# A change to a kernel

A Trainium2 kernel in raw Bass. Each change is traced through the code before it is run; then its result is given, and at the end why.

## The inputs

From the reference program:

~~~python
kernel_name = 'mk_adj_preln_d2_adj_r2_81eb5b'
_drawn_inputs = setup_inputs
def setup_inputs(seed: int=0):
    np.random.seed(seed)
    _w = jnp.asarray
    def _rec_inputs():
        import jax
        import jax.numpy as jnp
        _gk = jax.random.key(seed)
        x = -0.0005207 + 1.001 * jax.random.normal(jax.random.fold_in(_gk, 1), (8192, 128), jnp.float32)
        _w = (1.0 + jnp.arange(8192, dtype=jnp.float32)) ** (-0.5)
        _w = _w / _w.mean()
        _pij = jnp.clip(0.000488281 * _w[:, None] * _w[None, :], 0.0, 1.0)
        _a = jax.random.uniform(jax.random.fold_in(_gk, 2), (8192, 8192)) < _pij
        adj = _a.astype(jnp.int32)
        return (x, adj)
    x, adj = _rec_inputs()
    def _L0_gnn_setup():
        import jax, jax.numpy as jnp
        import numpy as np
        N = 4096
        D_IN = 128
        D_OUT = 128
        NEG_INF = -9000000000000000.0
        key = jax.random.key(seed)
        k1, k2, k3, k4 = jax.random.split(key, 4)
        node_features = jax.random.normal(k1, (N, D_IN), dtype=jnp.float32)
        adjacency_matrix = jax.random.randint(k2, (N, N), 0, 2, dtype=jnp.int32)
        W = jax.random.normal(k3, (D_OUT, D_IN), dtype=jnp.float32) / np.sqrt(D_IN)
        b_W = jnp.zeros((D_OUT,), dtype=jnp.float32)
        a_vec = jax.random.normal(k4, (2 * D_OUT,), dtype=jnp.float32) / np.sqrt(2 * D_OUT)
        b_a = jnp.zeros((1,), dtype=jnp.float32)
        return {'node_features': node_features, 'adjacency_matrix': adjacency_matrix, 'W': W, 'b_W': b_W, 'a_vec': a_vec, 'b_a': b_a}
    _L0_gnn_all = _L0_gnn_setup()
    _L0_gnn_in = {k: v for k, v in _L0_gnn_all.items() if k in ('W', 'b_W', 'a_vec', 'b_a')}
    del _L0_gnn_all
    def _L1_gnn_setup():
        import jax, jax.numpy as jnp
        import numpy as np
        N, F_IN, F_OUT = (4096, 128, 128)
        ALPHA = 0.2
        NEG = -9000000000000000.0
        key = jax.random.key(seed)
        k1, k2, k3, k4, k5 = jax.random.split(key, 5)
        h = jax.random.normal(k1, (N, F_IN), dtype=jnp.float32)
        adj = jax.random.randint(k2, (N, N), 0, 2, dtype=jnp.int32)
        W_w = jax.random.normal(k3, (F_IN, F_OUT), dtype=jnp.float32) / np.sqrt(F_IN)
        W_b = jax.random.normal(k4, (F_OUT,), dtype=jnp.float32) * 0.01
        a = jax.random.normal(k5, (2 * F_OUT, 1), dtype=jnp.float32) / np.sqrt(2 * F_OUT)
        return {'h': h, 'adj': adj, 'W_w': W_w, 'W_b': W_b, 'a': a}
    _L1_gnn_all = _L1_gnn_setup()
    _L1_gnn_in = {k: v for k, v in _L1_gnn_all.items() if k in ('W_w', 'W_b', 'a')}
    del _L1_gnn_all
    return {'x': x, 'adj': adj, 'L0_gnn_W': _L0_gnn_in['W'], 'L0_gnn_b_W': _L0_gnn_in['b_W'], 'L0_gnn_a_vec': _L0_gnn_in['a_vec'], 'L0_gnn_b_a': _L0_gnn_in['b_a'], 'L1_gnn_W_w': _L1_gnn_in['W_w'], 'L1_gnn_W_b': _L1_gnn_in['W_b'], 'L1_gnn_a': _L1_gnn_in['a']}
def setup_inputs(seed=0):
    import zlib
    import numpy as np
    out = dict(_drawn_inputs(seed))
    spreads = {'L0_gnn_b_W': (0.0, 0.1)}
    factors = {'L1_gnn_W_b': 6.954}
    for name, (base, spread) in spreads.items():
        noise = np.random.default_rng([zlib.crc32(name.encode()), seed]).standard_normal(out[name].shape)
        drawn = base * np.exp(spread * noise) if base else spread * noise
        out[name] = jnp.asarray(drawn.astype(out[name].dtype))
    for name, factor in factors.items():
        out[name] = (out[name] * factor).astype(out[name].dtype)
    return out
~~~

## The kernel

This version passes the check below. Parts that the changes do not touch are left out, as marked.

~~~python
import concourse.bass as bass
from concourse import mybir
from contextlib import ExitStack
import math
NODES = 8192
DIM = 128
LAYERS = 2
EPS = 1e-5
TILE = 128
TILES = NODES // TILE
ONE, POS_T, NEG_S = DIM, DIM + 1, DIM + 2
EXT = DIM + 3
TABLE = DIM + 2
LEAK = 0.2
NO_EDGE = 9e15
MAX_T, MAX_S, MAX_W, MAX_B = 16.0, 32.0, 1.0, 128.0
LIMITS = [MAX_W, MAX_B, MAX_S, MAX_T]
PLANES = 8
WORDS = NODES // PLANES
BANK = 512
QUARTERS = 4
QCOLS = NODES // QUARTERS
HALVES = 2
HCOLS = NODES // HALVES
ADJ_SLOTS = 4
ROW_C, OFF_C, END_C, SEL_C = 0, 1, 2, 3
EDGES_PER_ROW = 4
MARGIN = 4.0
LIST_SLOTS = 4
WEIGHT_SLOTS = 8
EXT_SLOTS = 4
X_SLOTS = 3
X_GROUP = 4
X_GROUPS = TILES // X_GROUP
NODE_ROUNDS = 7
DENSE_NODES = 4
DENSE_STEPS = TILES // DENSE_NODES
MASK_STEPS = 16
class EdgeList:
    def __init__(self, ident, tile, part, parts, cap, groups, chunks, base):
        self.id, self.tile, self.part, self.parts = ident, tile, part, parts
        self.cap, self.groups, self.chunks, self.base = cap, groups, chunks, base
        self.order = None
        self.first = None
def plan_lists():
    lists, base = [], 0
    for t in range(1, TILES):
        parts = 2 if t < 4 else 1
        cap = 32 if t < 8 else 24 if t < 20 else 16
        groups = 16 if t < 8 else 8
        mean = EDGES_PER_ROW * NODES * (math.sqrt(t + 1) - math.sqrt(t)) / math.sqrt(TILES) / parts
        chunks = math.ceil((mean + MARGIN * math.sqrt(mean)) / TILE)
        for part in range(parts):
            lists.append(EdgeList(len(lists), t, part, parts, cap, groups, chunks, base))
            base += chunks
    return lists, base
LISTS, CHUNKS = plan_lists()
EDGE_SLOTS = 0
for _e in LISTS:
    _e.first, EDGE_SLOTS = EDGE_SLOTS, EDGE_SLOTS + _e.cap
OF_TILE = [[e for e in LISTS if e.tile == t] for t in range(TILES)]
MAX_CHUNKS = max(e.chunks for e in LISTS)
MAX_CAP = max(e.cap for e in LISTS)
MAX_PICKS = max(e.cap * e.chunks for e in LISTS)
class Unit:
    def __init__(self, tile, lists):
        self.tile, self.lists = tile, lists
def plan_rounds():
    heavy, light = list(range(12)), list(range(12, TILES))
    order = light[-10:]
# ... lines 71 to 83 left out
    while waiting:
        budget = min(budget + 7, 14)
        lists = 0
        while waiting and waiting[0].lists[-1].round + 1 < k and lists + len(waiting[0].lists) <= 2:
            u = waiting[0]
            size = sum(e.chunks for e in u.lists)
# ... lines 90 to 94 left out
            lists += len(u.lists)
            sums.setdefault(k, []).append(waiting.pop(0))
        k += 1
    in_order = [Unit(t, OF_TILE[t]) for t in range(1, TILES)]
    in_order.insert(3 * DENSE_STEPS + 2, Unit(0, []))
    return order, extract, in_order, sums, k, first_dense
ORDER, EXTRACT, UNITS, SUMS, ROUNDS, FIRST_DENSE = plan_rounds()
TURN_0 = ORDER.index(0)
SUM_ORDER = [[u for k in range(ROUNDS) for u in SUMS.get(k, [])], UNITS]
FIRST_UNIT = [0, len(UNITS)]
U_OF = [{id(u): n for n, u in enumerate(us)} for us in SUM_ORDER]
FINISHED = [[u.tile for u in us] for us in SUM_ORDER]
F_OF = [{t: n for n, t in enumerate(ts)} for ts in FINISHED]
G_OF = []
# ... lines 109 to 111 left out
GATHERED, SUMMED, _done, _slots = [{}, {}], [{}, {}], 0, [0] * LIST_SLOTS
# ... lines 113 to 119 left out
IN_ORDER = [[e for u in us for e in u.lists] for us in SUM_ORDER]
BY_G = IN_ORDER[0] + IN_ORDER[1]
def packs(k, q):
    steps = MASK_STEPS // QUARTERS - 1
    return QUARTERS * k + q + 1 + (steps * QUARTERS if k > TURN_0 else steps * (q + 1) if k == TURN_0 else 0)
NODES_OF_ROUND = [list(range(TILES * k // NODE_ROUNDS, TILES * (k + 1) // NODE_ROUNDS)) for k in range(NODE_ROUNDS)]
def gat_kernel(nc, x, adj, w_0, b_w_0, a_vec_0, b_a_0, w_1, b_w_1, a_1, out):
    F32, F16, BF16, I8, I32, FP8 = (mybir.dt.float32, mybir.dt.float16, mybir.dt.bfloat16, mybir.dt.int8, mybir.dt.int32,
                                     mybir.dt.float8e4)
    ALU, ACT, AX = mybir.AluOpType, mybir.ActivationFunctionType, mybir.AxisListType
    ds = bass.ds
    table = [nc.dram_tensor(f"node_table_{l}", (NODES, TABLE), F32, kind="Internal").ap() for l in range(LAYERS)]
    st_dram = [nc.dram_tensor(f"t_and_neg_s_{l}", (2, NODES), F32, kind="Internal").ap() for l in range(LAYERS)]
    x1_dram = nc.dram_tensor("x_after_layer_0", (NODES, DIM), F32, kind="Internal").ap()
    with ExitStack() as ctx:
        def sb(name, shape, dt):
            return ctx.enter_context(nc.sbuf_tensor(name, shape, dt))
        def ps(name, cols=BANK):
            return ctx.enter_context(nc.psum_tensor(name, [128, cols], F32))
        def sem(name):
            return ctx.enter_context(nc.semaphore(name))
# ... lines 141 to 144 left out
        gathered = work[:, sign_bytes:sign_bytes + gathered_bytes].bitcast(F32).rearrange("p (s c d) -> p s c d", s=LIST_SLOTS, d=TABLE)
        member = sb("member", [128, CHUNKS * TILE], FP8)
# ... lines 147 to 164 left out
        list_hi = sb("list_hi", [128, 2, SEL_C + MAX_CAP], BF16)
        list_lo = sb("list_lo", [128, 2, SEL_C + MAX_CAP], BF16)
# ... lines 167 to 170 left out
        source = sb("source", [128, CHUNKS], I32)
# ... lines 172 to 179 left out
        weights = sb("weights", [128, WEIGHT_SLOTS, TILE], F32)
# ... lines 181 to 197 left out
        ident = sb("ident", [128, 128], F32)
# ... lines 199 to 201 left out
        before = sb("before", [128, 2, 128], F32)
# ... lines 203 to 230 left out
        ps_list = ps("ps_list")
        ps_s = ps("ps_s")
        acc = [ps(f"acc_{p}") for p in range(2)]
# ... lines 234 to 251 left out
        table_stored = [sem(f"table_stored_{p}") for p in range(EXT_SLOTS)]
        mean_ready, mean_kept, s_ready = sem("mean_ready"), sem("mean_kept"), sem("s_ready")
        rows_gathered = [sem(f"rows_gathered_{p}") for p in range(LIST_SLOTS)]
        s_spread, z_done, leaky_done, prob_done, lone_done, lone_summed, weighted, chunk_summed = \
            sem("s_spread"), sem("z_done"), sem("leaky_done"), sem("prob_done"), sem("lone_done"), sem("lone_summed"), sem("weighted"), \
            sem("chunk_summed")
        rden_done, x_done = sem("rden_done"), sem("x_done")
        x_old_loaded = [sem(f"x_old_loaded_{p}") for p in range(4)]
        x_stored = [sem(f"x_stored_{p}") for p in range(4)]
        broken_known, broken_counted, path_known = sem("broken_known"), sem("broken_counted"), sem("path_known")
        dve_steps = sem("dve_steps")
        N_CONST = 25 + PLANES
        x_src = [x, x1_dram]
        x_dst = [x1_dram, out]
        def tiles_of(units):
            return [u.tile for u in units]
        def lists_of(units):
            return [e for u in units for e in u.lists]
        def finish_index(l, t):
            return TILES * l + F_OF[l][t]
        def node_index(l, t):
            return t if l == 0 else TILES + F_OF[0][t]
        def x_of(m):
            return x_in[:, (m // X_GROUP) % X_SLOTS, m % X_GROUP, :] if m < TILES else x_new[:, (m - TILES) % 4, :]
        def load_x_old(eng, l, t):
            n = finish_index(l, t)
            if n >= 4:
                eng.wait_ge(x_done, n - 3)
            if l:
                m = F_OF[0][t]
                eng.wait_ge(x_stored[m % 4], 16 * (m // 4 + 1))
            eng.dma_start(x_old[:, n % 4, :], x_src[l][t * TILE:(t + 1) * TILE, :]).then_inc(x_old_loaded[n % 4], 16)
        def store_x_new(eng, l, t):
            n = finish_index(l, t)
            eng.wait_ge(x_done, n + 1)
            eng.dma_start(x_dst[l][t * TILE:(t + 1) * TILE, :], x_new[:, n % 4, :]).then_inc(x_stored[n % 4], 16)
        def dense_step_of(k):
            return k - FIRST_DENSE if 0 <= k - FIRST_DENSE < DENSE_STEPS else None
        def dense_bank(m):
            return ps_t if m >= TILES else acc[0]
        def store_table(eng, l, t):
            m = node_index(l, t)
            eng.wait_ge(ext_done, m + 1)
            eng.dma_start(table[l][t * TILE:(t + 1) * TILE, :], ext[:, m % EXT_SLOTS, 0:TABLE]).then_inc(table_stored[m % EXT_SLOTS], 16)
        def wait_table(eng, l):
            for p in range(EXT_SLOTS):
                eng.wait_ge(table_stored[p], 16 * TILES // EXT_SLOTS * (l + 1))
# ... lines 299 to 329 left out
        def _(pool):
            pool.memset(minus_half[:], -0.5).then_inc(constants, 1)
            pool.memset(averager[:], 1.0 / NODES).then_inc(constants, 1)
            pool.memset(ident[:], 0.0).then_inc(constants, 1)
            pool.memset(before[:], 1.0).then_inc(constants, 1)
            pool.memset(mean_row[:, DIM:DIM + 1], 1.0).then_inc(constants, 1)
            pool.memset(list_lo[:, :, ROW_C:ROW_C + 1], 0.0).then_inc(constants, 1)
            pool.wait_ge(constants, 6)
            pool.affine_select(out=ident[:], in_=ident[:], compare_op=ALU.not_equal, fill=1.0, base=0,
# ... lines 339 to 355 left out
                          allow_small_or_imprecise_dtypes=True).then_inc(constants, 1)
            for b in range(PLANES):
                pool.memset(bit_word[:, b:b + 1], WORDS << b).then_inc(constants, 1)
            pool.wait_ge(constants, 16 + PLANES)
            pool.tensor_scalar(word_part[:], count_h[:, 0:WORDS], 1.0 / WORDS, 1.0, ALU.mult, ALU.mult).then_inc(constants, 1)
            pool.tensor_scalar(ident_h[:, 0, :], ident[:], 1.0, 1.0, ALU.mult, ALU.mult).then_inc(constants, 1)
            pool.wait_ge(constants, 18 + PLANES)
            for b in range(1, PLANES):
                pool.tensor_scalar(ident_h[:, b, :], ident[:], float(1 << b), 1.0, ALU.mult, ALU.mult).then_inc(constants, 1)
            nat_v = nat[:].rearrange("p (c t) -> p c t", c=2)
            def power(m):
                pool.wait_ge(var_done, m + 1)
                if m >= 2:
                    pool.wait_ge(ext_done, m - 1)
                pool.tensor_tensor(rstd[:, m % 2, :], var_eps[:, m % 2, :], minus_half[:], ALU.pow).then_inc(rstd_done, 1)
            def node_sums(l, t):
                m = node_index(l, t)
                pool.wait_ge(ext_done, m + 1)
                if m % TILES == 0:
# ... lines 375 to 379 left out
                    pool.wait_ge(summed_h, m)
                    pool.tensor_tensor(h_sum[:], h_sum[:], ext[:, m % EXT_SLOTS, 0:DIM], ALU.add).then_inc(summed_h, 1)
                pool.tensor_copy(nat_v[:, :, t:t + 1], ext[:, m % EXT_SLOTS, POS_T:NEG_S + 1].rearrange("p (c o) -> p c o", o=1)) \
                    .then_inc(st_kept, 1)
            def gather(l, e):
                g = G_OF[l][e.id]
                pool.wait_ge(list_ready, e.order + 1)
                if g >= LIST_SLOTS:
                    pool.wait_ge(chunk_summed, SUMMED[(g - LIST_SLOTS) // len(LISTS)][BY_G[g - LIST_SLOTS].id])
                for c in range(e.chunks):
                    pool.indirect_dma_start(out=gathered[:, g % LIST_SLOTS, c, :], out_offset=None, in_=table[l],
                                            in_offset=bass.IndirectOffsetOnAxis(ap=source[:, e.base + c:e.base + c + 1], axis=0)) \
                        .then_inc(rows_gathered[g % LIST_SLOTS], 16)
            for k in range(ROUNDS + 1):
                if k < NODE_ROUNDS:
                    for m in NODES_OF_ROUND[k]:
                        power(m)
                        if m:
                            node_sums(0, m - 1)
                if k == NODE_ROUNDS:
                    node_sums(0, TILES - 1)
# ... lines 401 to 413 left out
        def _(pe):
            pe.wait_ge(weights_loaded, 7 * 16)
            pe.wait_ge(constants, 7)
            for l in range(LAYERS):
                pe.transpose((ps_t if l else ps_s)[:, 0:128], w_raw[l][:], ident[:]).then_inc(setup_pe, 1)
            pe.wait_ge(setup_dve, LAYERS)
            w_oi = [w_raw[0], w_tr[1]]
            for l in range(LAYERS):
                pe.matmul(ps_h[:, 8 * l:8 * l + 3], w_oi[l][:], id_and_a[l][:, DIM:EXT], start=True, stop=True) \
                  .then_inc(setup_pe, 1)
                pe.matmul(acc[l][:, 0:EXT], b_wide[l], id_and_a[l], start=True, stop=True).then_inc(setup_pe, 1)
            pe.wait_ge(setup_dve, LAYERS + 1)
            pe.wait_ge(constants, N_CONST)
            def pack(k, q):
# ... lines 428 to 438 left out
                for b in range(PLANES // QUARTERS * q, PLANES // QUARTERS * (q + 1)):
                    for h in range(2):
                        first = WORDS * b + BANK * h
                        mm = pe.matmul(packed[:, BANK * h:BANK * (h + 1)], ident_h[:, b, :], sign[:, k % 2, first:first + BANK],
                                       start=False, stop=(b == PLANES - 1), skip_group_check=True)
                mm.then_inc(pack_done, 1)
            def turn_mask(q):
                pe.wait_ge(cast_done, QUARTERS * TURN_0 + q + 1)
                for j in range(MASK_STEPS // QUARTERS * q, MASK_STEPS // QUARTERS * (q + 1)):
# ... lines 448 to 451 left out
                    for c in range(BANK // TILE):
                        first = BANK * j + TILE * c
                        mm = pe.matmul(packed[:, BANK * (j % 2) + TILE * c:BANK * (j % 2) + TILE * (c + 1)],
                                       sign[:, TURN_0 % 2, first:first + TILE], ident_h[:, 0, :], start=True, stop=True,
                                       skip_group_check=True)
                    mm.then_inc(pack_done, 1)
            def pack_or_turn(k, q):
                if k == TURN_0:
                    turn_mask(q)
                elif k < TILES:
                    pack(k, q)
            def spread_s_row(l):
                pe.wait_ge(diag_ready, l + 1)
                if l:
                    pe.wait_ge(x_done, F_OF[0][0] + 1)
                pe.matmul(dense_acc[:, 0:TILE], averager[:], dense_w[:, 0:TILE], start=True, stop=True).then_inc(s_row_spread, 1)
            def dense_sum(l, g):
                n = DENSE_STEPS * l + g
                pe.wait_ge(dense_masked, n + 1)
                if g == 0:
                    pe.wait_ge(s_row_ready, l + 1)
                    if l == 0:
                        pe.wait_ge(ext_done, TILES)
                for c in range(DENSE_NODES):
                    mm = pe.matmul(dense_acc[:, 0:DIM + 1], dense_w[:, TILE * c:TILE * (c + 1)], dense_h[:, n % 2, c, 0:DIM + 1],
                                   start=(g == 0 and c == 0), stop=False, skip_group_check=True)
                mm.then_inc(dense_summed, 1)
            def offsets(e):
                pe.wait_ge(degree_known, e.order + 1)
                if e.order:
                    pe.wait_ge(list_ready, e.order)
                pe.matmul(ps_list[:, 0:1], before[:, 0, :], degree[:, e.id:e.id + 1], start=True, stop=True)
                pe.matmul(ps_list[:, 1:2], before[:, 1, :], degree[:, e.id:e.id + 1], start=True, stop=True).then_inc(offset_ready, 1)
            def turn_list(e):
                pe.wait_ge(split_ready, e.order + 1)
                pe.wait_ge(member_ready, e.order + 1)
                width, p = SEL_C + e.cap, e.order % 2
                for c in range(e.chunks):
                    lhs = member[:, TILE * (e.base + c):TILE * (e.base + c + 1)]
                    pe.matmul(ps_list[:, width * c:width * (c + 1)], lhs, list_hi[:, p, 0:width], start=True, stop=False,
                              skip_group_check=True)
                    mm = pe.matmul(ps_list[:, width * c:width * (c + 1)], lhs, list_lo[:, p, 0:width], start=False, stop=True,
                                   skip_group_check=True)
                mm.then_inc(list_turned, 1)
            def spread_s(l, units):
                lists = lists_of(units)
                if not lists:
                    return
                first = G_OF[l][lists[0].id]
                pe.wait_ge(s_ready, l + 1)
                if first:
                    pe.wait_ge(z_done, first)
                for e in lists:
                    g = G_OF[l][e.id]
                    for c in range(e.chunks):
                        col = MAX_CHUNKS * (g % LIST_SLOTS) + c
                        for part in range(3):
                            mm = pe.matmul(ps_s[:, col:col + 1], member[:, TILE * (e.base + c):TILE * (e.base + c + 1)],
                                           s_parts[:, e.tile, part:part + 1], start=(part == 0), stop=(part == 2), skip_group_check=True)
                    mm.then_inc(s_spread, 1)
            def sum_lone(l, u):
                n = finish_index(l, u.tile)
                pe.wait_ge(lone_done, n + 1)
                pe.wait_ge(mean_kept, l + 1)
                to = acc[n % 2] if u.lists else dense_acc
                return pe.matmul(to[:, 0:DIM + 1], lone[:, n % 2, :], mean_row[:], start=bool(u.lists), stop=not u.lists, skip_group_check=True)
            def sum_unit(l, u):
# ... lines 519 to 522 left out
                if n >= 2:
                    pe.wait_ge(x_done, n - 1)
                if n == 0:
                    pe.wait_ge(ext_done, TILES)
                sum_lone(l, u)
                for e in u.lists:
                    g = G_OF[l][e.id]
                    pe.wait_ge(rows_gathered[g % LIST_SLOTS], 16 * GATHERED[l][e.id])
                    for c in range(e.chunks):
                        w = SUMMED[l][e.id] - e.chunks + c
                        pe.wait_ge(weighted, w + 1)
                        pe.matmul(acc[n % 2][:, 0:DIM + 1], weights[:, w % WEIGHT_SLOTS, :], gathered[:, g % LIST_SLOTS, c, 0:DIM + 1],
                                  start=False, stop=(e is u.lists[-1] and c == e.chunks - 1), skip_group_check=True).then_inc(chunk_summed, 1)
            def turn(m):
                pe.wait_ge(centred_done, m + 1)
                if m >= TILES:
                    pe.wait_ge(mean_kept, 1)
                if m:
                    pe.wait_ge(copied, m)
                if m > TILES:
                    pe.wait_ge(ext_done, m)
                pe.transpose(ps_t[:, 0:DIM], centred[:, m % 2, :], ident[:]).then_inc(turned, 1)
            def project(m):
                pe.wait_ge(copied, m + 1)
                if m:
                    pe.wait_ge(ext_done, m)
                pe.matmul(dense_bank(m)[:, 0:EXT], centred_t[:, m % 2, :], w_ext[m // TILES][:], start=True, stop=True).then_inc(projected, 1)
            def close_nodes(l):
                pe.wait_ge(summed_h, TILES * (l + 1))
                pe.wait_ge(copied, TILES * (l + 1))
                pe.wait_ge(ext_done, TILES * (l + 1))
                pe.matmul(ps_t[:, 0:DIM], averager[:], h_sum[:], start=True, stop=True).then_inc(mean_ready, 1)
# ... lines 555 to 612 left out
        def _(act):
            def cast(k, q):
                n = HALVES * k + q // 2
                act.wait_ge(adj_loaded[n % ADJ_SLOTS], 16 * (n // ADJ_SLOTS + 1))
                if k >= 2:
                    act.wait_ge(pack_done, packs(k - 2, q))
                t, part = ORDER[k], q % 2
                nc.scalar.activation(sign[:, k % 2, QCOLS * q:QCOLS * (q + 1)], adj_sb[:, n % ADJ_SLOTS, QCOLS * part:QCOLS * (part + 1)],
                                     ACT.Relu, saturate=False, accum_out=true_degree[:, QUARTERS * t + q:QUARTERS * t + q + 1]).then_inc(cast_done, 1)
            def keep_mask(j):
                act.wait_ge(pack_done, packs(TURN_0 - 1, QUARTERS - 1) + j + 1)
                nc.scalar.activation(mask_t[:, BANK * j:BANK * (j + 1)], packed[:, BANK * (j % 2):BANK * (j % 2 + 1)], ACT.Sign,
                                     saturate=False, accum_out=mask_degree[:, j:j + 1]).then_inc(mask_kept, 1)
            def load_dense(l, g):
                n = DENSE_STEPS * l + g
                if g == 0:
                    wait_table(act, l)
                if n == 0:
                    act.wait_ge(centred_done, TILES)
                if n >= 2:
                    act.wait_ge(dense_summed, n - 1)
                rows = table[l].rearrange("(t p) d -> p t d", p=TILE)
                act.dma_start(dense_h[:, n % 2, :, :], rows[:, DENSE_NODES * g:DENSE_NODES * (g + 1), :]).then_inc(dense_loaded[n % 2], 16)
            def dense_prob(l, g):
                n = DENSE_STEPS * l + g
                act.wait_ge(dense_leaky, n + 1)
                width = DENSE_NODES * TILE
                nc.scalar.activation(dense_w[:, 0:width], dense_w[:, 0:width], ACT.Exp).then_inc(dense_exp, 1)
            def keep_s_row(l):
                act.wait_ge(s_row_spread, l + 1)
                nc.scalar.copy(s_row[:], dense_acc[:, 0:TILE]).then_inc(s_row_ready, 1)
            def copy_turned(m):
                act.wait_ge(turned, m + 1)
                if m >= 2:
                    act.wait_ge(projected, m - 1)
                nc.scalar.copy(centred_t[:, m % 2, :], ps_t[:, 0:DIM]).then_inc(copied, 1)
            def load_x(g):
                act.wait_ge(centred_done, X_GROUP * (g - X_SLOTS + 1))
                act.dma_start(x_in[:, g % X_SLOTS, :, :], x.rearrange("(t m) d -> m t d", m=TILE)[:, X_GROUP * g:X_GROUP * (g + 1), :]) \
                   .then_inc(x_loaded[g % X_SLOTS], 16)
            def exp(l, e):
                g = G_OF[l][e.id]
                act.wait_ge(leaky_done, g + 1)
                if g >= LIST_SLOTS:
                    act.wait_ge(weighted, SUMMED[(g - LIST_SLOTS) // len(LISTS)][BY_G[g - LIST_SLOTS].id])
                nc.scalar.activation(prob[:, g % LIST_SLOTS, 0:e.chunks], leaky[:, g % LIST_SLOTS, 0:e.chunks], ACT.Exp).then_inc(prob_done, 1)
            def node_0(m):
                if m == 0:
                    copy_turned(0)
                if m + 1 < TILES:
                    copy_turned(m + 1)
                    if (m + 1) % X_GROUP == X_GROUP - 1 and (m + 1) // X_GROUP + X_SLOTS < X_GROUPS:
                        load_x((m + 1) // X_GROUP + X_SLOTS)
                if m:
                    store_table(act, 0, m - 1)
            def cast_ahead(k, q):
                if k + 1 < TILES:
                    cast(k + 1, q)
# ... lines 671 to 685 left out
                def cast_or_keep(q):
                    cast_ahead(k, q)
                    if k == TURN_0:
                        for j in range(MASK_STEPS // QUARTERS * q, MASK_STEPS // QUARTERS * (q + 1)):
                            keep_mask(j)
# ... lines 691 to 723 left out
        def _(dve):
            steps = [0]
            def step(ins):
                steps[0] += 1
                ins.then_inc(dve_steps, 1)
                return steps[0]
            def settle(n=None):
                dve.wait_ge(dve_steps, steps[0] if n is None else n)
            def node_stats(m):
                if m >= TILES:
                    dve.wait_ge(x_done, m - TILES + 1)
                else:
                    dve.wait_ge(x_loaded[(m // X_GROUP) % X_SLOTS], 16 * (m // X_GROUP // X_SLOTS + 1))
                if m >= 2:
                    dve.wait_ge(mean_done, m - 1)
                nc.vector.bn_stats(stats[:, m % 2, :], x_of(m)).then_inc(stats_done, 1)
            def node_mean(m):
                dve.wait_ge(stats_done, m + 1)
                if m >= 2:
                    dve.wait_ge(centred_done, m - 1)
                    dve.wait_ge(var_done, m - 1)
                nc.vector.bn_aggr(mean_var[:, m % 2, :], stats[:, m % 2, :]).then_inc(mean_done, 1)
            def node_centre(m):
                dve.wait_ge(mean_done, m + 1)
                if m >= 2:
                    dve.wait_ge(turned, m - 1)
                nc.vector.tensor_scalar(centred[:, m % 2, :], x_of(m), mean_var[:, m % 2, 0:1], 0.0, ALU.subtract, ALU.max) \
                    .then_inc(centred_done, 1)
                if m >= 2:
                    dve.wait_ge(rstd_done, m - 1)
                nc.vector.tensor_scalar(var_eps[:, m % 2, :], mean_var[:, m % 2, 1:2], EPS, None, ALU.add).then_inc(var_done, 1)
            def node_ext(m):
                dve.wait_ge(projected, m + 1)
                dve.wait_ge(rstd_done, m + 1)
                if m >= EXT_SLOTS:
                    dve.wait_ge(table_stored[m % EXT_SLOTS], 16 * (m // EXT_SLOTS))
                    dve.wait_ge(summed_h, m - EXT_SLOTS + 1)
                    dve.wait_ge(st_kept, m - EXT_SLOTS + 1)
                nc.vector.scalar_tensor_tensor(out=ext[:, m % EXT_SLOTS, :], in0=dense_bank(m)[:, 0:EXT], scalar=rstd[:, m % 2, 0:1],
                                               in1=bias[m // TILES][:], op0=ALU.mult, op1=ALU.add).then_inc(ext_done, 1)
# ... lines 764 to 779 left out
            for l in range(LAYERS):
                dve.wait_ge(setup_pe, l + 1)
                nc.vector.tensor_copy(w_tr[l][:], (ps_t if l else ps_s)[:, 0:128]).then_inc(setup_dve, 1)
            dve.wait_ge(setup_dve, LAYERS)
            step(nc.vector.tensor_copy(w_ext[0][:, 0:DIM], w_tr[0][:]))
            step(nc.vector.tensor_copy(w_ext[1][:, 0:DIM], w_raw[1][:]))
            dve.wait_ge(setup_pe, 3 * LAYERS)
            for l in range(LAYERS):
                step(nc.vector.tensor_copy(w_ext[l][:, DIM:EXT], ps_h[:, 8 * l:8 * l + 3]))
                step(nc.vector.tensor_copy(bias[l][:], acc[l][:, 0:EXT]))
            settle()
            for l in range(LAYERS):
                step(nc.vector.tensor_scalar(bias[l][:, ONE:ONE + 1], bias[l][:, ONE:ONE + 1], 1.0, None, ALU.add))
            nc.vector.tensor_tensor(bias[0][:, NEG_S:NEG_S + 1], bias[0][:, NEG_S:NEG_S + 1], b_a_sb[:], ALU.subtract) \
                .then_inc(setup_dve, 1)
            settle()
            dve.wait_ge(setup_dve, LAYERS + 1)
            dve.wait_ge(constants, N_CONST)
            def group_tops(e):
                dve.wait_ge(pack_done, packs(ORDER.index(e.tile), QUARTERS - 1))
                stride = e.groups * e.parts
                for i in range(e.groups):
                    first = e.parts * i + e.part
                    ins = nc.vector.max(out=slots[:, e.order % 2, 8 * i:8 * (i + 1)], in_=packed[:, first:WORDS:stride])
                    if i == e.groups - 1:
                        ins.then_inc(tops_done, 1)
                    else:
                        step(ins)
            def largest_of(out, start, other, rounds):
                at = start
                for r in range(rounds):
                    best = step(nc.vector.max(out=out[:, 8 * r:8 * (r + 1)], in_=at))
                    if r < rounds - 1:
                        dve.wait_ge(dve_steps, best)
                        to = other[r % 2]
                        step(nc.vector.match_replace(out=to, in_to_replace=out[:, 8 * r:8 * (r + 1)], in_values=at, imm_value=-1.0))
                        settle()
                        at = to
            def word_tops(e):
                p, n = e.order % 2, 8 * e.groups
                dve.wait_ge(tops_done, e.order + 1)
                settle()
                largest_of(found[:, p, 0:e.cap], slots[:, p, 0:n], [slots_b[:, p, 0:n], slots[:, p, 0:n]], e.cap // 8)
            def read_words(e):
                p = e.order % 2
                settle()
                step(nc.vector.tensor_scalar(found_i[:, p, 0:e.cap], found[:, p, 0:e.cap], float(WORDS), None, ALU.mult))
            def read_word(e):
                p = e.order % 2
                settle()
                step(nc.vector.tensor_scalar(word_i[:, p, 0:e.cap], found_i[:, p, 0:e.cap], WORDS - 1, None, ALU.bitwise_and))
            def wide(tile, e):
                return tile[:, e.order % 2, 0:e.cap * PLANES].rearrange("p (s b) -> p s b", b=PLANES)
            def read_bits(e):
                p, shape = e.order % 2, [128, e.cap, PLANES]
                step(nc.vector.tensor_tensor(wide(bits, e), found_i[:, p, 0:e.cap].unsqueeze(2).to_broadcast(shape),
                                             bit_word[:].unsqueeze(1).to_broadcast(shape), ALU.bitwise_and))
            def read_columns(e):
                p, shape = e.order % 2, [128, e.cap, PLANES]
                settle(steps[0] - 1)
                step(nc.vector.tensor_tensor(wide(column, e), word_i[:, p, 0:e.cap].unsqueeze(2).to_broadcast(shape),
                                             plane_col[:].unsqueeze(1).to_broadcast(shape), ALU.add))
            def edge_keys(e):
                p, n = e.order % 2, e.cap * PLANES
                settle()
                step(nc.vector.scalar_tensor_tensor(out=keys[:, p, 0:n], in0=bits[:, p, 0:n], scalar=0.0, in1=column[:, p, 0:n],
                                                    op0=ALU.not_equal, op1=ALU.mult))
            def edge_tops(e):
                p, n = e.order % 2, e.cap * PLANES
                settle()
                largest_of(row_list[:, p, 2:2 + e.cap], keys[:, p, 0:n], [keys_b[:, p, 0:n], keys[:, p, 0:n]], e.cap // 8)
            def know_degree(e):
                if e.parts > 1:
                    return
                dve.wait_ge(cast_done, QUARTERS * (ORDER.index(e.tile) + 1))
                nc.vector.tensor_reduce(degree[:, e.id:e.id + 1], true_degree[:, QUARTERS * e.tile:QUARTERS * (e.tile + 1)], AX.X, ALU.add) \
                    .then_inc(degree_known, 1)
            def count_edges(e):
                p, found_in = e.order % 2, is_edge[:, e.first:e.first + e.cap]
                settle()
                step(nc.vector.tensor_scalar(found_in, row_list[:, p, 2:2 + e.cap], 0.0, None, ALU.is_gt))
                if e.parts > 1:
                    settle()
                    nc.vector.tensor_reduce(degree[:, e.id:e.id + 1], found_in, AX.X, ALU.add).then_inc(degree_known, 1)
            def keep_offsets(e):
                p = e.order % 2
                dve.wait_ge(offset_ready, e.order + 1)
                return step(nc.vector.tensor_copy(row_list[:, p, 0:2], ps_list[:, 0:2]))
            def spread_rows(e):
                p, n, width = e.order % 2, e.chunks * TILE, 2 + e.cap
                if e.order >= 2:
                    dve.wait_ge(list_turned, e.order - 1)
                kept = keep_offsets(e)
                dve.wait_ge(dve_steps, kept)
                high = step(nc.vector.tensor_copy(list_hi[:, p, OFF_C:OFF_C + width], row_list[:, p, 0:width]))
                begin = step(nc.vector.tensor_scalar(begun[:, p, 0:n], count_h[:, 0:n], row_list[:, p, 0:1], None, ALU.is_ge, saturate=False))
                dve.wait_ge(dve_steps, high)
                nc.vector.tensor_tensor(list_lo[:, p, OFF_C:OFF_C + width], row_list[:, p, 0:width], list_hi[:, p, OFF_C:OFF_C + width],
                                        ALU.subtract).then_inc(split_ready, 1)
                dve.wait_ge(dve_steps, begin)
                nc.vector.scalar_tensor_tensor(out=member[:, TILE * e.base:TILE * e.base + n], in0=count_h[:, 0:n],
                                               scalar=row_list[:, p, 1:2], in1=begun[:, p, 0:n], op0=ALU.is_lt, op1=ALU.mult, saturate=False) \
                    .then_inc(member_ready, 1)
                step(nc.vector.tensor_scalar(overfull[:, e.id:e.id + 1], row_list[:, p, 1:2], float(-n), None, ALU.add))
# ... lines 884 to 902 left out
            def add_s_and_t(l, e):
                g = G_OF[l][e.id]
                slot = g % LIST_SLOTS
                dve.wait_ge(rows_gathered[slot], 16 * GATHERED[l][e.id])
                if g >= LIST_SLOTS:
                    dve.wait_ge(leaky_done, g - LIST_SLOTS + 1)
                nc.vector.tensor_tensor(z[:, slot, 0:e.chunks], ps_s[:, MAX_CHUNKS * slot:MAX_CHUNKS * slot + e.chunks],
                                        gathered[:, slot, 0:e.chunks, POS_T:POS_T + 1].rearrange("p c o -> p (c o)"), ALU.add) \
                    .then_inc(z_done, 1)
            def leak(l, e):
                g = G_OF[l][e.id]
                slot = g % LIST_SLOTS
                dve.wait_ge(z_done, g + 1)
                if g >= LIST_SLOTS:
                    dve.wait_ge(prob_done, g - LIST_SLOTS + 1)
                nc.vector.scalar_tensor_tensor(out=leaky[:, slot, 0:e.chunks], in0=z[:, slot, 0:e.chunks], scalar=LEAK,
                                               in1=z[:, slot, 0:e.chunks], op0=ALU.mult, op1=ALU.max).then_inc(leaky_done, 1)
            def mark_lone(l, u):
                n = finish_index(l, u.tile)
                ids = [e.id for e in OF_TILE[u.tile]]
                if ids:
                    dve.wait_ge(degree_known, OF_TILE[u.tile][-1].order + 1)
                    of_tile = degree[:, ids[0]:ids[0] + 1]
                else:
# ... lines 927 to 931 left out
                if n >= 2:
                    dve.wait_ge(x_done, n - 1)
                nc.vector.tensor_scalar(lone[:, n % 2, :], ident[:], of_tile, None, ALU.is_gt).then_inc(lone_done, 1)
            def weigh(l, e):
                g = G_OF[l][e.id]
                slot = g % LIST_SLOTS
                dve.wait_ge(prob_done, g + 1)
                dve.wait_ge(list_ready, e.order + 1)
                for c in range(e.chunks):
                    w = SUMMED[l][e.id] - e.chunks + c
                    if w >= WEIGHT_SLOTS:
                        dve.wait_ge(chunk_summed, w - WEIGHT_SLOTS + 1)
                    nc.vector.tensor_scalar(weights[:, w % WEIGHT_SLOTS, :], row_name[:], row_of[:, e.base + c:e.base + c + 1],
                                            prob[:, slot, c:c + 1], ALU.is_equal, ALU.mult).then_inc(weighted, 1)
            def whole(l, u):
                return acc[finish_index(l, u.tile) % 2] if u.lists else dense_acc
            def invert(l, u):
                n = finish_index(l, u.tile)
                if u.lists:
                    dve.wait_ge(chunk_summed, SUMMED[l][u.lists[-1].id])
                else:
                    dve.wait_ge(lone_summed, l + 1)
                nc.vector.reciprocal(rden[:, n % 2, :], whole(l, u)[:, DIM:DIM + 1]).then_inc(rden_done, 1)
            def finish(l, u):
                n = finish_index(l, u.tile)
                dve.wait_ge(rden_done, n + 1)
                dve.wait_ge(x_old_loaded[n % 4], 16 * (n // 4 + 1))
                if n >= 4:
                    dve.wait_ge(x_stored[n % 4], 16 * (n // 4))
                    dve.wait_ge(centred_done, TILES + min(n - 3, TILES))
                nc.vector.scalar_tensor_tensor(out=x_new[:, n % 4, :], in0=whole(l, u)[:, 0:DIM], scalar=rden[:, n % 2, :],
                                               in1=x_old[:, n % 4, :], op0=ALU.mult, op1=ALU.add).then_inc(x_done, 1)
# ... lines 964 to 977 left out
            def dense_mask(l, g):
                n = DENSE_STEPS * l + g
                width = DENSE_NODES * TILE
                dve.wait_ge(dense_exp, n + 1)
                if n == 0:
                    dve.wait_ge(mask_kept, MASK_STEPS)
                nc.vector.tensor_tensor(dense_w[:, 0:width], dense_w[:, 0:width], mask_t[:, width * g:width * (g + 1)], ALU.mult) \
                    .then_inc(dense_masked, 1)
            def keep_largest(l, k, values):
                step(nc.vector.tensor_reduce(largest[:, n_limits * l + k:n_limits * l + k + 1], values, AX.X, ALU.max,
                                             apply_absolute_value=True))
            def open_layer(l):
                dve.wait_ge(st_kept, TILES * (l + 1))
                t_all, neg_s = nat[:, 0:TILES], nat[:, TILES:2 * TILES]
                if l:
                    dve.wait_ge(s_spread, len(LISTS))
                    dve.wait_ge(dense_summed, DENSE_STEPS)
                nc.vector.tensor_scalar(dense_w[:, 0:TILE], ident[:], nat[:, TILES:TILES + 1], float(-NODES), ALU.mult, ALU.mult) \
# ... lines 996 to 1028 left out
            def choose_path():
                dve.wait_ge(broken_counted, 1)
                step(nc.vector.tensor_scalar(flagged[:], ps_t[:, 0:n_flags], 0.0, None, ALU.not_equal))
                settle()
                step(nc.vector.tensor_reduce(verdict[:], flagged[:], AX.X, ALU.max))
                settle()
                nc.vector.tensor_scalar(use_general[:], verdict[:], 0.0, None, ALU.is_gt).then_inc(path_known, 1)
            def find_edges(e):
                word_tops(e)
                read_words(e)
                read_word(e)
                read_bits(e)
                read_columns(e)
                edge_keys(e)
                edge_tops(e)
                count_edges(e)
            pending = []
            def choose_pending():
                while pending:
                    choose_sources(pending.pop())
            def rest_of(e):
                know_degree(e)
                choose_pending()
                find_edges(e)
                spread_rows(e)
                pending.append(e)
# ... lines 1055 to 1127 left out
            def scores(u):
                if u.lists:
                    dve.wait_ge(s_spread, G_OF[1][u.lists[-1].id] + 1)
                for e in u.lists:
                    add_s_and_t(1, e)
                for e in u.lists:
                    leak(1, e)
# ... lines 1135 to 1159 left out
            def __init__(self, l):
                self.x_loaded, self.x_normal, self.scaled = sem(f"gx_loaded_{l}"), sem(f"gx_normal_{l}"), sem(f"gx_scaled_{l}")
                self.node_steps, self.turned, self.copied = sem(f"gnode_steps_{l}"), sem(f"gturned_{l}"), sem(f"gcopied_{l}")
                self.projected, self.node_done = sem(f"gprojected_{l}"), sem(f"gnode_done_{l}")
                self.nat_turned, self.nat_copied = sem(f"gnat_turned_{l}"), sem(f"gnat_copied_{l}")
                self.st_stored, self.t_loaded = sem(f"gst_stored_{l}"), sem(f"gt_loaded_{l}")
                self.rows_loaded, self.row_steps = sem(f"grows_loaded_{l}"), sem(f"grow_steps_{l}")
                self.shifted, self.exp_done = sem(f"gshifted_{l}"), sem(f"gexp_done_{l}")
                self.p_turned, self.p_copied, self.p_used = sem(f"gp_turned_{l}"), sem(f"gp_copied_{l}"), sem(f"gp_used_{l}")
                self.x_done, self.x_stored = sem(f"gx_done_{l}"), sem(f"gx_stored_{l}")
        G = [GeneralSems(l) for l in range(LAYERS)]
        general_block = ctx.enter_context(nc.Block())
        def in_order(eng, counter, base, steps):
            done = [0]
            def step(ins):
                done[0] += 1
                assert done[0] <= steps
                ins.then_inc(counter, 1)
                eng.wait_ge(counter, base + done[0])
                eng.nop(nofuse=True)
            return step
# ... lines 1181 to 1202 left out
        def _(pool):
            with pool.If(pool.value_load(use_general[0:1, 0:1]) > 0):
                for l in range(LAYERS):
                    with pool.Fori(0, TILES) as t:
                        pool.wait_ge(G[l].x_normal, t + 1)
                        pool.nop(nofuse=True)
                        pool.tensor_tensor(rstd[:, 0, :], var_eps[:, 0, :], minus_half[:], ALU.pow).then_inc(G[l].scaled, 1)
# ... lines 1210 to 1311 left out
_INS = ['x', 'adj', 'L0_gnn_W', 'L0_gnn_b_W', 'L0_gnn_a_vec', 'L0_gnn_b_a', 'L1_gnn_W_w', 'L1_gnn_W_b', 'L1_gnn_a']
def kernel(**inputs):
# ... lines 1314 to 1319 left out
    for name in _INS:
        a = _np.ascontiguousarray(inputs[name])
        arrays[f"in_{name}_dram"] = a
        args.append(nc.dram_tensor(f"in_{name}_dram", a.shape, _mybir.dt.from_np(a.dtype), kind="ExternalInput").ap())
    args.append(nc.dram_tensor("out_0_dram", (NODES, DIM), _mybir.dt.float32, kind="ExternalOutput").ap())
# ... lines 1325 to 1328 left out
~~~

## The check

Each version is built for the chip and then run in the instruction-level simulator with its race detector on. The run must end, and the outputs must be finite and agree with the reference within bounds. A version can fail by a data race, a semaphore race, a deadlock, NaN or inf, wrong values, a read of memory that it has not written, or a refusal by the build. The simulator fills memory that was never written with NaN and refuses most reads of bytes that still belong to an earlier tile.

## Change 1, to the kernel above

~~~diff
--- before.py
+++ after.py
@@ -25,6 +25,7 @@
 ADJ_SLOTS = 4
 ROW_C, OFF_C, END_C, SEL_C = 0, 1, 2, 3
 EDGES_PER_ROW = 4
+QUADRANT = 32
 MARGIN = 4.0
 LIST_SLOTS = 4
 WEIGHT_SLOTS = 8
@@ -37,11 +38,13 @@
 DENSE_STEPS = TILES // DENSE_NODES
 MASK_STEPS = 16
 class EdgeList:
-    def __init__(self, ident, tile, part, parts, cap, groups, chunks, base):
+    def __init__(self, ident, tile, part, parts, cap, groups, rows, base):
         self.id, self.tile, self.part, self.parts = ident, tile, part, parts
-        self.cap, self.groups, self.chunks, self.base = cap, groups, chunks, base
+        self.cap, self.groups, self.rows, self.chunks, self.base = cap, groups, rows, math.ceil(rows / TILE), base
         self.order = None
         self.first = None
+    def rows_of(self, c):
+        return min(TILE, self.rows - TILE * c)
 def plan_lists():
     lists, base = [], 0
     for t in range(1, TILES):
@@ -49,10 +52,10 @@
         cap = 32 if t < 8 else 24 if t < 20 else 16
         groups = 16 if t < 8 else 8
         mean = EDGES_PER_ROW * NODES * (math.sqrt(t + 1) - math.sqrt(t)) / math.sqrt(TILES) / parts
-        chunks = math.ceil((mean + MARGIN * math.sqrt(mean)) / TILE)
+        rows = QUADRANT * math.ceil((mean + MARGIN * math.sqrt(mean)) / QUADRANT)
         for part in range(parts):
-            lists.append(EdgeList(len(lists), t, part, parts, cap, groups, chunks, base))
-            base += chunks
+            lists.append(EdgeList(len(lists), t, part, parts, cap, groups, rows, base))
+            base += lists[-1].chunks
     return lists, base
 LISTS, CHUNKS = plan_lists()
 EDGE_SLOTS = 0
@@ -258,6 +261,7 @@
         rden_done, x_done = sem("rden_done"), sem("x_done")
         x_old_loaded = [sem(f"x_old_loaded_{p}") for p in range(4)]
         x_stored = [sem(f"x_stored_{p}") for p in range(4)]
+        cleared = sem("cleared")
         broken_known, broken_counted, path_known = sem("broken_known"), sem("broken_counted"), sem("path_known")
         dve_steps = sem("dve_steps")
         N_CONST = 25 + PLANES
@@ -362,6 +366,7 @@
             pool.wait_ge(constants, 18 + PLANES)
             for b in range(1, PLANES):
                 pool.tensor_scalar(ident_h[:, b, :], ident[:], float(1 << b), 1.0, ALU.mult, ALU.mult).then_inc(constants, 1)
+            pool.memset(gathered, 0.0).then_inc(cleared, 1)
             nat_v = nat[:].rearrange("p (c t) -> p c t", c=2)
             def power(m):
                 pool.wait_ge(var_done, m + 1)
@@ -386,9 +391,12 @@
                 pool.wait_ge(list_ready, e.order + 1)
                 if g >= LIST_SLOTS:
                     pool.wait_ge(chunk_summed, SUMMED[(g - LIST_SLOTS) // len(LISTS)][BY_G[g - LIST_SLOTS].id])
+                if g < LIST_SLOTS:
+                    pool.wait_ge(cleared, 1)
                 for c in range(e.chunks):
-                    pool.indirect_dma_start(out=gathered[:, g % LIST_SLOTS, c, :], out_offset=None, in_=table[l],
-                                            in_offset=bass.IndirectOffsetOnAxis(ap=source[:, e.base + c:e.base + c + 1], axis=0)) \
+                    r = e.rows_of(c)
+                    pool.indirect_dma_start(out=gathered[0:r, g % LIST_SLOTS, c, :], out_offset=None, in_=table[l],
+                                            in_offset=bass.IndirectOffsetOnAxis(ap=source[0:r, e.base + c:e.base + c + 1], axis=0)) \
                         .then_inc(rows_gathered[g % LIST_SLOTS], 16)
             for k in range(ROUNDS + 1):
                 if k < NODE_ROUNDS:
@@ -487,10 +495,11 @@
                 pe.wait_ge(member_ready, e.order + 1)
                 width, p = SEL_C + e.cap, e.order % 2
                 for c in range(e.chunks):
-                    lhs = member[:, TILE * (e.base + c):TILE * (e.base + c + 1)]
-                    pe.matmul(ps_list[:, width * c:width * (c + 1)], lhs, list_hi[:, p, 0:width], start=True, stop=False,
+                    r = e.rows_of(c)
+                    lhs = member[:, TILE * (e.base + c):TILE * (e.base + c) + r]
+                    pe.matmul(ps_list[0:r, width * c:width * (c + 1)], lhs, list_hi[:, p, 0:width], start=True, stop=False,
                               skip_group_check=True)
-                    mm = pe.matmul(ps_list[:, width * c:width * (c + 1)], lhs, list_lo[:, p, 0:width], start=False, stop=True,
+                    mm = pe.matmul(ps_list[0:r, width * c:width * (c + 1)], lhs, list_lo[:, p, 0:width], start=False, stop=True,
                                    skip_group_check=True)
                 mm.then_inc(list_turned, 1)
             def spread_s(l, units):
@@ -504,9 +513,9 @@
                 for e in lists:
                     g = G_OF[l][e.id]
                     for c in range(e.chunks):
-                        col = MAX_CHUNKS * (g % LIST_SLOTS) + c
+                        col, r = MAX_CHUNKS * (g % LIST_SLOTS) + c, e.rows_of(c)
                         for part in range(3):
-                            mm = pe.matmul(ps_s[:, col:col + 1], member[:, TILE * (e.base + c):TILE * (e.base + c + 1)],
+                            mm = pe.matmul(ps_s[0:r, col:col + 1], member[:, TILE * (e.base + c):TILE * (e.base + c) + r],
                                            s_parts[:, e.tile, part:part + 1], start=(part == 0), stop=(part == 2), skip_group_check=True)
                     mm.then_inc(s_spread, 1)
             def sum_lone(l, u):
@@ -529,9 +538,9 @@
                     g = G_OF[l][e.id]
                     pe.wait_ge(rows_gathered[g % LIST_SLOTS], 16 * GATHERED[l][e.id])
                     for c in range(e.chunks):
-                        w = SUMMED[l][e.id] - e.chunks + c
+                        w, r = SUMMED[l][e.id] - e.chunks + c, e.rows_of(c)
                         pe.wait_ge(weighted, w + 1)
-                        pe.matmul(acc[n % 2][:, 0:DIM + 1], weights[:, w % WEIGHT_SLOTS, :], gathered[:, g % LIST_SLOTS, c, 0:DIM + 1],
+                        pe.matmul(acc[n % 2][:, 0:DIM + 1], weights[0:r, w % WEIGHT_SLOTS, :], gathered[0:r, g % LIST_SLOTS, c, 0:DIM + 1],
                                   start=False, stop=(e is u.lists[-1] and c == e.chunks - 1), skip_group_check=True).then_inc(chunk_summed, 1)
             def turn(m):
                 pe.wait_ge(centred_done, m + 1)
@@ -792,6 +801,7 @@
                 step(nc.vector.tensor_scalar(bias[l][:, ONE:ONE + 1], bias[l][:, ONE:ONE + 1], 1.0, None, ALU.add))
             nc.vector.tensor_tensor(bias[0][:, NEG_S:NEG_S + 1], bias[0][:, NEG_S:NEG_S + 1], b_a_sb[:], ALU.subtract) \
                 .then_inc(setup_dve, 1)
+            step(nc.vector.memset(ps_list[:], 0.0))
             settle()
             dve.wait_ge(setup_dve, LAYERS + 1)
             dve.wait_ge(constants, N_CONST)
@@ -866,7 +876,7 @@
                 dve.wait_ge(offset_ready, e.order + 1)
                 return step(nc.vector.tensor_copy(row_list[:, p, 0:2], ps_list[:, 0:2]))
             def spread_rows(e):
-                p, n, width = e.order % 2, e.chunks * TILE, 2 + e.cap
+                p, n, width = e.order % 2, e.rows, 2 + e.cap
                 if e.order >= 2:
                     dve.wait_ge(list_turned, e.order - 1)
                 kept = keep_offsets(e)
~~~

### Trace

1. Hunks in order.
- `QUADRANT = 32`: a new constant.
- `EdgeList`: takes `rows`, derives `chunks = ceil(rows / TILE)`, adds `rows_of(c)`.
- `plan_lists`: `rows` is rounded to 32, and `base` advances by `chunks`.
- `cleared`: one new semaphore.
- Pool: `pool.memset(gathered, 0.0)` after the `ident_h` planes.
- `gather`: waits `cleared` for g < 4; output and index are cut to partitions 0:r.
- `turn_list`: `member` columns and `ps_list` partitions cut to r.
- `spread_s`: `ps_s` partitions and `member` columns cut to r.
- `sum_unit`: contraction cut to partitions 0:r of `weights` and `gathered`.
- DVE: a memset of `ps_list` as a `step` in setup.
- `spread_rows`: `n = e.rows`, which affects `begun`, `member` and `overfull`.

2. Do the chunk counts or bases move? Old: ceil(v/128). New: ceil(32·ceil(v/32)/128), which is equal because 128 is a multiple of 32. Tile 1 (two parts): mean 848.3, v = 964.8, rows 992, chunks 8, last r = 96. Tile 3: mean 548.8, v = 642.5, rows 672, chunks 6, last r = 32. Tile 4: mean 966.9, v = 1091.3, rows 1120, chunks 9, last r = 96. Tile 5: v = 992.4, rows 1024, chunks 8, last r = 128. `MAX_CHUNKS` stays 9, and every table built from `chunks` is unchanged. r is always 32, 64, 96 or 128 and never zero.

3. Is the capacity now too small? `overfull` compares the list end with n. The mean weight of the inputs is about (181.0 − 1.46)/8192 rather than 181.0/8192, so true tile means are about 0.8% over the formula. Tile 4: about 975 against 1120, with a deviation of 31, or 4.7 deviations. Tile 1 per part: about 855 against 992, again 4.7. A list whose v lies just under a multiple of 32 has about 3.7 or 3.8 deviations. With 66 lists an overflow is rare, and `overfull` looks like a flag leading to `use_general`, whose consumer `mark_broken` is partly left out. This is a small residue of risk.

4. `member`: columns TILE·base to +n are written by `spread_rows`. `turn_list` and `spread_s` read TILE·(base+c) to +r; for the last chunk, 128c + r = rows = n. Tile 3: 640 + 32 = 672. No unwritten column is read by a printed line, and `member_ready` is still waited.

5. Legality of the cut matmuls. The stationary `member` slice has r columns, so output is partitions 0..r−1 beginning at 0. The Trainium skill's PSUM page says `first_mm` clears bits over the bank times the quadrants written, rounded up to 32; r is a multiple of 32, so no half-quadrant is touched. The `list_hi`/`list_lo` pair is start then accumulate on the same columns and the same quadrants, back to back, so no other start falls between. The three parts in `spread_s` are likewise consecutive per column. In `sum_unit` both operands begin at partition 0 with K = r, and output remains 128 partitions of `acc`; rows r..127 formerly had nothing to contribute when no edge lay beyond n. The group is opened by `sum_lone` with start True, so accumulation stays valid.

6. `ps_list` partitions r..127 of the last chunk: are they unwritten when read? `choose_sources` is partly left out, but presumably reads all 128 partitions. `step(nc.vector.memset(ps_list[:], 0.0))` fills all 512 fp32 columns, and widest use is 9·35 = 315. After list 0 these rows can hold an older list's values, finite. Whatever goes into `source` and `row_of` there reaches only `source[0:r]` for gathering and `weights[0:r]` for summing, so stale indices are never followed in printed code.

7. Does that memset race? Before it on DVE come the `ps_h` copies and a `settle()`; even if `ps_h` shares this bank (its declaration is left out), those reads are finished, and PE writes were complete by `dve.wait_ge(setup_pe, 3 * LAYERS)`. PE may run on once the preceding `setup_dve` increment lands, before the memset ends. Its first printed `ps_list` access is `offsets`, behind `degree_known`, which DVE raises in `know_degree` or `count_edges`, both issued after the `settle()` following the memset. PE packing goes to `packed`, a different tensor. So there is no collision here. Step numbers come from `steps[0]`, so the added step shifts nothing. A 4-byte DVE write to PSUM is legal.

8. `gathered` rows r..127: `add_s_and_t` still reads `gathered[:, slot, 0:e.chunks, POS_T]` on all 128 partitions. The memset covers 4·9·130 = 4680 fp32 per partition. Order: memset → `cleared` → Pool waits for g = 0..3 → DMA issue → `rows_gathered` → DVE. That chain orders the memset before both the DMA write and the DVE read. For g ≥ 4, say g = 4 in slot 0, the same Pool queue has passed `cleared`, and `chunk_summed` for g = 0 shows PE done; DVE's z read preceded `prob`, `weighted` and that matmul. Stale rows come from earlier DMAs of the slot, already counted in the cumulative `rows_gathered`.

9. Could the early memset hit another user of `work`? It starts at `sign_bytes`, past the sign area, and within `work` `cast` writes only `sign`. The lines giving the layout of `work` are partly left out; no printed early write uses this range under another name. GpSimd writes SBUF here, which is legal, and a contiguous view needs no odd pattern. `cleared` is separate from `constants`, so `N_CONST` = 33 is untouched.

10. `ps_s` rows r..127: also read in full by `add_s_and_t`. Columns reach MAX_CHUNKS·4 = 36. Setup's `pe.transpose(ps_s[:, 0:128], w_raw[0])` wrote columns 0..127 on all partitions, so the first stale value is a weight, about 0.1 to 0.4 in magnitude. Thus z is finite; later trips hold older s values. `leaky` and `exp` stay finite, and the resulting `prob` enters only `weights` rows that PE does not read. PE's write of the next `ps_s` columns still waits `z_done`, and DVE's wait on `s_spread` is intact.

11. Gather of r partitions: index `source[0:r]` and output `gathered[0:r]` agree in partitions, and each DMA still adds 16, so `16 * GATHERED` matches. Rows below r without an edge have zeros from `member`, as before. Layer 1 (g ≥ 66) follows the same waits, and SUMMED counts chunks, which are unchanged.

12. Weighing: each narrowed producer has either a narrowed consumer or a full-width reader over initialised finite bytes. The riskiest access is the full-partition `ps_s` read, closed by the full setup transpose; next is the `gathered` read, closed by `cleared`. Remaining doubt lies in the unseen `work` layout and `choose_sources`. The forecast is that the version will pass.

Verdict before the run: it passes the check (chance of passing: 83 in 100).

### Result

The version passed the check. It also gave the right result on a Trainium2 chip.

## Why change 1 passed

A near version read memory that it had not written, or went out of bounds:

~~~text
RuntimeError: Attempt to read data for psum tensor ps_list (id: 2) accessed memory that's partially uninitialized
~~~

From that version to this one:

~~~diff
--- before.py
+++ after.py
@@ -262,4 +262,5 @@
         x_old_loaded = [sem(f"x_old_loaded_{p}") for p in range(4)]
         x_stored = [sem(f"x_stored_{p}") for p in range(4)]
+        cleared = sem("cleared")
         broken_known, broken_counted, path_known = sem("broken_known"), sem("broken_counted"), sem("path_known")
         dve_steps = sem("dve_steps")
@@ -366,4 +367,5 @@
             for b in range(1, PLANES):
                 pool.tensor_scalar(ident_h[:, b, :], ident[:], float(1 << b), 1.0, ALU.mult, ALU.mult).then_inc(constants, 1)
+            pool.memset(gathered, 0.0).then_inc(cleared, 1)
             nat_v = nat[:].rearrange("p (c t) -> p c t", c=2)
             def power(m):
@@ -390,4 +392,6 @@
                 if g >= LIST_SLOTS:
                     pool.wait_ge(chunk_summed, SUMMED[(g - LIST_SLOTS) // len(LISTS)][BY_G[g - LIST_SLOTS].id])
+                if g < LIST_SLOTS:
+                    pool.wait_ge(cleared, 1)
                 for c in range(e.chunks):
                     r = e.rows_of(c)
@@ -798,4 +802,5 @@
             nc.vector.tensor_tensor(bias[0][:, NEG_S:NEG_S + 1], bias[0][:, NEG_S:NEG_S + 1], b_a_sb[:], ALU.subtract) \
                 .then_inc(setup_dve, 1)
+            step(nc.vector.memset(ps_list[:], 0.0))
             settle()
             dve.wait_ge(setup_dve, LAYERS + 1)
~~~

The change narrows the producers of a list's last chunk to `r = e.rows_of(c)` partitions, while some readers stay full width. `turn_list` now writes `ps_list[0:r, ...]`. For tile 3 the last chunk has r = 32, so 96 partitions of its columns get no matmul output. The place most exposed is whatever reads those columns on all partitions.

The near version shows it: its run stopped on a read of "psum tensor ps_list" that is "partially uninitialized". The differing line that answers this is `step(nc.vector.memset(ps_list[:], 0.0))`. The following `settle()` orders it before DVE's later work, and PE's first printed use of `ps_list` is in `offsets`, behind `degree_known`, which DVE raises after that. The reader is likely `choose_sources`, whose body is left out.

The other differing lines, `pool.memset(gathered, 0.0)` with `cleared`, do the same for `add_s_and_t`, which reads `gathered[:, slot, 0:e.chunks, POS_T:POS_T + 1]` on every partition. What their absence alone gives is not run.

`ps_s` needs no fill: the setup transpose into `(ps_t if l else ps_s)[:, 0:128]` covers columns 0 to 35. Finite leftovers reach only `weights` rows from r up, which `weights[0:r, ...]` excludes. The rule on unwritten reads comes from the check and the message.

The trace in hindsight. The forecast was right. Step 6 decided it, finding the `ps_list` rows from r up and the memset that fills them; steps 8 and 10 closed `gathered` and `ps_s`. No step that the forecast needs is false, but step 10 gives a wrong size: `L0_gnn_W` is drawn with a deviation of 1/sqrt(128), about 0.088, so most of the stale weights are below 0.1 rather than 0.1 to 0.4; they are finite all the same. Step 6 rested on a guess about `choose_sources` ("presumably reads all 128 partitions"); the near version's message supports a read beyond the written part. Step 9 rested on the left-out layout of `work`, and step 3 on the unseen use of `overfull`, for which it names a `mark_broken` that no printed line holds. The pass settles those doubts for the inputs run. The recount holds: tile 1 rows 992, tile 3 rows 672 with r = 32, tile 4 rows 1120 with 9 chunks, 4 · 9 · 130 = 4680 elements, and columns up to 9 · 35 = 315.

To carry over. When a change cuts a matmul or gather to fewer partitions, list every reader of that buffer that still spans all 128, and for each find the earlier write that fills the rest and the wait that orders it.
